# A change to a kernel

A Trainium2 kernel in raw Bass. Each change is traced through the code before it is run; then its result is given, and at the end why.

## The inputs

From the reference program:

~~~python
kernel_name = 'mk_perceiver_d1_seqx_r4_4e488f'
~~~

The reference program's inputs, by name, type and shape:

~~~text
x: float32 [64, 32, 256]
ctx_768: float32 [64, 257, 192]
mask_BxS_bf1: bool [64, 32]
mask_BxS2_bf1: bool [64, 257]
L0_xattn_Wq: float32 [256, 128]
L0_xattn_Wk: float32 [192, 128]
L0_xattn_Wv: float32 [192, 256]
L0_xattn_W_film_in: float32 [256, 512]
L0_xattn_b_film_in: float32 [512]
L0_xattn_W_film_out: float32 [256, 512]
L0_xattn_b_film_out: float32 [512]
L0_xattn_g_norm_in: float32 [256]
L0_xattn_b_norm_in: float32 [256]
L0_xattn_g_norm_out: float32 [256]
L0_xattn_b_norm_out: float32 [256]
L0_xattn_g_ffn: float32 [256]
L0_xattn_b_ffn: float32 [256]
L0_xattn_W1: float32 [256, 1024]
L0_xattn_b1: float32 [1024]
L0_xattn_W2: float32 [1024, 256]
L0_xattn_b2: float32 [256]
L0_xattn_log_dt: float32 [256]
L0_xattn_A_re: float32 [256, 64]
L0_xattn_A_im: float32 [256, 64]
L0_xattn_C_re: float32 [256, 64]
L0_xattn_C_im: float32 [256, 64]
L0_xattn_D_skip: float32 [256]
L0_xattn_mod_gate: float32 []
L0_attn_wq: float32 [256, 256]
L0_attn_wk: float32 [256, 256]
L0_attn_wv: float32 [256, 256]
L0_attn_wo: float32 [256, 256]
L0_ffn_w1: float32 [8, 256, 128]
L0_ffn_b1: float32 [8, 128]
L0_ffn_w2: float32 [8, 128, 256]
L0_ffn_b2: float32 [8, 256]
L0_ffn_centroids: float32 [8, 256]
L0_ffn_w_route: float32 [8, 256]
~~~

## The kernel

This version passes the check below. Parts that the changes do not touch are left out, as marked.

~~~python
from contextlib import ExitStack
import numpy as np
import concourse.bass as bass
from concourse import mybir
from concourse.alu_op_type import AluOpType as ALU
F32 = mybir.dt.float32
I32 = mybir.dt.int32
U8 = mybir.dt.uint8
ACT = mybir.ActivationFunctionType
AXX = mybir.AxisListType.X
ET = mybir.EngineType
NB, T, D = 64, 32, 256
G, DV = 257, 192
H, DH = 4, 32
TOPK, NS = 32, 64
HID, NE = 1024, 8
BT = 128 // T
# ... lines 18 to 35 left out
    def count(self, per, more):
        if self.static:
            v = per * (self.base + self.c) + more
            return v if v > 0 else None
        return self.base * per + (per * self.c + more)
    def half(self, per, more):
        if self.static:
            v = per * ((self.base + self.c) // 2) + more
            return v if v > 0 else None
        return self.base * (per // 2) + (per * (self.c // 2) + more)
def wait(eng, sem, value):
    if value is not None:
        eng.wait_ge(sem, value)
def wait_apart(eng, sem, value, passed):
    wait(eng, sem, value)
    if value is not None and not isinstance(value, int):
        eng.sem_inc(passed, 1)
def build(nc, d, out):
    with ExitStack() as ctx:
# ... lines 55 to 63 left out
        ident = sb("ident", [128, 128])
        sel = sb("sel", [128, T])
        block_mask = sb("block_mask", [128, BT, T])
        wq = sb("wq", [128, 2, 128])
        wk_pad = sb("wk_pad", [128, H, DV])
        film1 = sb("film1", [128, 4 * D])
        film2 = sb("film2", [65, 4 * D])
        w1 = sb("w1", [128, 2, HID])
# ... lines 72 to 75 left out
        gout = sb("gout", [128, D])
# ... lines 77 to 80 left out
        route = sb("route", [128, 2, 2 * NE])
        e_w1 = sb("e_w1", [128, 2, HID])
        e_w2 = expw[:, HID // 128:HID // 128 + NE, :]
        e_b1 = sb("e_b1", [128, NE])
# ... lines 85 to 91 left out
        ctx_n = [sb(f"ctx_n{i}", [128, BT, 2, DV]) for i in range(2)]
        ctx_l = [sb(f"ctx_l{i}", [128, DV]) for i in range(2)]
# ... lines 94 to 97 left out
        at = {"ang": 0}
# ... lines 99 to 111 left out
        qT = sb("qT", [128, 128])
        qk1 = sb("qk1", [128, BT, H, T])
        work = sb("work", [128, BT, G])
        expo = sb("expo", [128, BT, G])
        prob = sb("prob", [128, BT, G])
        am = sb("am", [128, G])
        qk2 = sb("qk2", [65, BT, H, T])
        top = sb("top", [128, BT, TOPK])
        nmax = sb("nmax", [128, BT])
        psum_row = sb("psum_row", [128, BT])
        rsum_row = sb("rsum_row", [128, BT])
        tm_tile = sb("tm_tile", [128, BT])
        wsel = sb("wsel", [128, BT, T])
        amT = sb("amT", [128, 2, 128])
        z = sb("z", [128, DV])
        zT1 = sb("zT1", [128, 128])
        zT2 = sb("zT2", [65, 128])
# ... lines 129 to 134 left out
        hT = over("ang", D)
        act1 = over("ang", HID // 128, 128)
        xt2 = over("ang", D)
        u_c = over("ang", D)
        xb_c = over("ang", D)
        x1 = over("ang", D)
        xl2 = over("ang", D)
# ... lines 142 to 145 left out
        x2 = [over("ang", D) for _ in range(2)]
        nmax_c = sb("nmax_c", [128, 1])
        p_c = sb("p_c", [128, T])
        sum_c = sb("sum_c", [128, 1])
        rsum_c = sb("rsum_c", [128, 1])
        pn_c = sb("pn_c", [128, T])
        pT_c = sb("pT_c", [128, T])
        pT_blk = sb("pT_blk", [128, BT, T])
        xl3 = over("ang", D)
        xT3 = over("ang", D)
        act2 = over("ang", NE, 128)
        acc = [over("ang", D) for _ in range(2)]
        dots = sb("dots", [128, 2 * NE])
        logit = sb("logit", [128, NE])
        best = sb("best", [128, NE])
        nbest = sb("nbest", [128, 1])
        e_d = sb("e_d", [128, NE])
        pg = sb("pg", [128, NE])
        sum_d = sb("sum_d", [128, 1])
        rsum_d = sb("rsum_d", [128, 1])
        gate = sb("gate", [128, NE])
        gateT = sb("gateT", [NE, 128])
        out_sb = [sb(f"out_sb{i}", [128, D]) for i in range(2)]
        bn = [sb(f"bn{i}", [128, 6]) for i in range(4)]
        mv = [sb(f"mv{i}", [128, 2]) for i in range(4)]
        var_in = [sb(f"var_in{i}", [128, 4]) for i in range(4)]
        rstd = [sb(f"rstd{i}", [128, 1]) for i in range(4)]
        nw_h = sb("nw_h", [128, 2 * NT])
        nw_t = sb("nw_t", [128, 2 * NT])
        inorm = sb("inorm", [128, 1])
# ... lines 176 to 211 left out
        S = [pb("S0"), pb("S1")]
        PA = pb("PA")
        B0, B1 = pb("B0"), pb("B1")
        C0 = pb("C0")
        D0, D1 = pb("D0"), pb("D1")
# ... lines 217 to 224 left out
        chains = {n: sem("self_" + n) for n in "tm g0 g1 g2 g3 len bn0 bn1 bn2 bn3 top taken u xhat xf logit best pg rsd yb rsc pn pT".split()}
        passed_v, passed_g = sem("passed_v"), sem("passed_g")
        ld_ctx = [sem("ld_ctx0"), sem("ld_ctx1")]
        st_out = [sem("st_out0"), sem("st_out1")]
# ... lines 229 to 242 left out
        def _(sp):
# ... lines 244 to 283 left out
            def step(a, b, c, dd):
                if a:
                    wait(sp, s["z_v"], a.count(1, -1))
                    at = ld_ctx[a.p]
# ... lines 288 to 316 left out
        def _(pool):
# ... lines 318 to 331 left out
            def chained(ops, done):
                ops = list(ops)
                for k, op in enumerate(ops):
# ... lines 335 to 339 left out
                    else:
                        ins.then_inc(s[done], 1)
            nc.gpsimd.memset(wk_pad[:, :, :], 0.0).then_inc(s["wk_zero"], 1)
            pool.wait_ge(s["wk_zero"], 1)
            nc.gpsimd.memset(qk2[64:65, :, :, :], 1.0).then_inc(s["ones_set"], 1)
            nc.gpsimd.memset(zT2[64:65, :], 1.0).then_inc(s["ones_set"], 1)
# ... lines 346 to 355 left out
            def chain(ops, done, name, tile):
                ops = list(ops)
                links = len(ops) - 1
                for k, op in enumerate(ops):
                    ins = op()
                    if k < links:
                        ins.then_inc(chains[name], 1)
                        wait_apart(pool, chains[name], tile.count(links, k + 1), passed_g)
                    else:
                        ins.then_inc(s[done], 1)
            def norm(k, tile):
                wait_apart(pool, s[f"st{k}_v"], tile.count(1, 1), passed_g)
                w, h, y, t = (var_in[k][:, i:i + 1] for i in range(4))
                v = mv[k][:, 1:2]
                chain([lambda: nc.gpsimd.tensor_scalar(h, v, EPS, -0.5, ALU.add, ALU.mult),
                       lambda: nc.gpsimd.tensor_scalar(w, v, EPS, None, ALU.add),
                       *newton(w, h, rstd[k][:, 0:1], t)], f"rs{k}_g", f"g{k}", tile)
            def length(tile):
                w, h, y, t = (var_in[3][:, i:i + 1] for i in range(4))
                v = mv[3][:, 1:2]
                wait_apart(pool, s["rs3_g"], tile.count(1, 1), passed_g)
                chain([lambda: nc.gpsimd.tensor_scalar(h, v, -0.5, None, ALU.mult),
                       *newton(v, h, y, t),
# ... lines 379 to 407 stand in the diff
            run(ET.Pool, step)
        @block.scalar
        def _(act):
            A = nc.scalar.activation
            def copy(dst, src, done):
                A(dst, src, ACT.Copy).then_inc(s[done], 1)
            def gelus(dst, half, bank, bias, mm, done, tile):
                wait(act, s[mm], tile.count(1, 1))
                for k in range(4 * half, 4 * half + 4):
                    ins = A(dst[:, k, :], bank[:, 128 * (k % 4):128 * (k % 4) + 128], ACT.Gelu, bias=bias[:, k:k + 1])
                ins.then_inc(s[done], 1)
            def step(a, b, c, dd):
                one = lambda t: t.count(1, 1)
                def exps(q):
                    wait(act, s["prob_v"], a.count(4, 0))
                    for k in range(2):
                        wait(act, s["nmax_v"], a.count(2, q + 1))
                        wait(act, s["mr1_v"], a.count(4, 2 * q + k + 1))
                        A(expo[:, 2 * q + k, :], S[k][:, 0:G], ACT.Exp, bias=nmax[:, 2 * q + k:2 * q + k + 1], scale=SCALE).then_inc(s["exp_a"], 1)
# ... lines 427 to 465 stand in the diff
                if dd:
                    wait(act, s["gT_mm"], one(dd))
                    copy(gateT[:, :], D0[0:NE, 384:512], "gT_a")
                if b:
                    wait(act, s["hT_mm"], one(b))
# ... lines 471 to 487 stand in the diff
            for j, power in enumerate(WEXP):
                A(ang[:, j, :], s4a[:, 1, :], ACT.Copy, scale=float(power)).then_inc(s["setup_mul"], 1)
            act.wait_ge(s["setup_mul"], NPOW)
            A(ang[:, NPOW:NPOW + NP, :], ang[:, 0:NP, :], ACT.Identity, scale=1 / TWO_PI, bias=phase[:, 0:1])
            A(ang[:, NPOW + NP:2 * NPOW, :], ang[:, NP:NPOW, :], ACT.Identity, scale=1 / TWO_PI, bias=phase[:, 1:2]).then_inc(s["setup_turn"], 1)
            for j, power in enumerate(WEXP):
                ins = A(expw[:, j, :], s4a[:, 0, :], ACT.Exp, scale=float(power))
            ins.then_inc(s["setup_exp"], 1)
# ... lines 496 to 498 left out
            A(ang[:, NP:NPOW, :], ang[:, NP:NPOW, :], ACT.Sin, bias=phase[:, 3:4]).then_inc(s["setup_sin"], 1)
# ... lines 500 to 507 left out
        def _(dve):
# ... lines 509 to 515 left out
            for t in range(NT):
                V.bn_stats(bn_x[:, t % 2, :], x_all[:, t, :]).then_inc(s["bn_v"], 1)
# ... lines 518 to 535 left out
            def setup_late():
# ... lines 537 to 588 left out
                wide = lambda v, n: v.rearrange("p (o b) -> p o b", o=1).broadcast_to([128, n, D])
# ... lines 590 to 601 left out
                V.tensor_scalar(qk_w[:, :, :].rearrange("p a b -> p (a b)"), C0[:, :], 0.25, None, ALU.mult).then_inc(s["b1_sb"], 1)
# ... lines 603 to 605 left out
                dve.wait_ge(s["cent_t"], 1)
                V.tensor_copy(route[:, :, NE:2 * NE], S[1][:, 0:2 * NE].rearrange("p (a b) -> p a b", a=2)).then_inc(s["qkw_sb"], 1)
                dve.wait_ge(s["kf_sb"], 1)
            def stats(k, src, tile, done):
                V.bn_stats(bn[k][:, :], src).then_inc(chains[f"bn{k}"], 1)
                wait_apart(dve, chains[f"bn{k}"], tile.count(1, 1), passed_v)
                V.bn_aggr(mv[k][:, :], bn[k][:, :]).then_inc(s[done], 1)
# ... lines 613 to 630 stand in the diff
                        else:
                            wait_apart(dve, chains["taken"], a.count(12, 6 * q + 2 * (r8 - 2) + k + 1), passed_v)
                        V.max(top[:, 2 * q + k, 8 * r8:8 * r8 + 8], work[:, 2 * q + k, :]).then_inc(chains["top"], 1)
# ... lines 634 to 640 stand in the diff
                        wait(dve, s["exp_a"], a.count(4, 2 * q + k + 1))
                        V.scalar_tensor_tensor(prob[:, 2 * q + k, :], work[:, 2 * q + k, :], TAKEN, expo[:, 2 * q + k, :], ALU.is_equal, ALU.mult,
                                               accum_out=psum_row[:, 2 * q + k:2 * q + k + 1]).then_inc(s["prob_v"], 1)
# ... lines 644 to 775 stand in the diff
                    following = Tile(a.base, a.c + 1)
                step(a, b, c, dd, following)
            norm_input(Tile(0, 0))
            step_on(*tiles(0, 0))
            setup_late()
            run(ET.DVE, step_on)
        @block.tensor
        def _(pe):
            MM, TR = nc.tensor.matmul, nc.tensor.transpose
            def transposes(dst, src, done):
                for k in range(2):
                    ins = TR(dst[:, 128 * k:128 * k + 128], src[:, 128 * k:128 * k + 128], ident[:, :])
                ins.then_inc(s[done], 1)
            def step(a, b, c, dd):
                one = lambda t: t.count(1, 1)
                def scores(k):
                    wait(pe, s["qk_a"], one(a))
                    if k == 0:
                        pe_ctx = a.half(N_CTX, N_CTX)
                        wait(pe, ld_ctx[a.p], pe_ctx)
                    if k >= 2:
                        wait(pe, s["mr1_v"], a.count(4, k - 1))
                        wait(pe, s["exp_a"], a.count(4, k - 1))
# ... lines 799 to 842 stand in the diff
                    wait(pe, s["exp_a"], a.count(4, 0))
                    for h in range(H):
# ... lines 845 to 850 stand in the diff
                        for k in range(2):
                            ins = MM(C0[:, D + 128 * m:D + 128 * m + 128], qk_w[:, k, 128 * m:128 * m + 128], xT2[:, 128 * k:128 * k + 128], start=k == 0, stop=k == 1)
# ... lines 853 to 864 stand in the diff
                        rows = slice(T * k, T * k + T)
                        for m in range(2):
# ... lines 867 to 898 stand in the diff
                        for j in range(4):
                            vals = v_c[:, :].rearrange("p (j2 j t) -> p j2 j t", j2=2, j=4)[:, :, j, :]
                            o = C0[T * j:T * j + T, D + 64 * k:D + 64 * k + 64].rearrange("p (a t) -> p a t", a=2)
# ... lines 902 to 924 stand in the diff
                        if k == 4:
# ... lines 926 to 957 stand in the diff
            pe.wait_ge(s["ld_film"], LD_FILM)
            for rows, m, (f_in, f_out) in ((slice(0, 128), 128, (B0, B1)), (slice(128, 192), 64, (D0, D1))):
                for f, bank in enumerate((f_in, f_out)):
                    for k in range(2):
# ... lines 962 to 967 stand in the diff
            ins.then_inc(s["b1_mm"], 1)
            for m in range(2):
                for k in range(2):
                    ins = MM(C0[:, m * D:m * D + D], awq[:, k, 128 * m:128 * m + 128], awk[:, k, :], start=k == 0, stop=k == 1)
            ins.then_inc(s["qkw_mm"], 1)
            pe.wait_ge(s["cent_n"], 1)
            pe.wait_ge(s["b1_sb"], 1)
            for k in range(2):
                ins = TR(S[1][:, NE * k:NE * k + NE], cent[:, 128 * k:128 * k + 128], ident[0:NE, 0:NE])
# ... lines 977 to 981 left out
            MM(D1[0:T, 0:D], one0[:, :], dskip[:, :], start=False, stop=True).then_inc(s["kt_mm"], 1)
# ... lines 983 to 990 left out
def _constants():
# ... lines 992 to 994 left out
    C, S = np.cos(ph), -np.sin(ph)
    one, alt, nil = np.ones((1, T)), ((-1.0) ** np.arange(T))[None], np.zeros((1, T))
# ... lines 997 to 1000 left out
    half = np.repeat([0.0, 1.0], NS)
# ... lines 1002 to 1006 left out
    return {
        "ident": np.eye(128, dtype=f),
        "sel": np.tile(np.eye(T, dtype=f), (H, 1)),
# ... lines 1010 to 1061 left out
~~~

## The check

Each version is built for the chip and then run in the instruction-level simulator with its race detector on. The run must end, and the outputs must be finite and agree with the reference within bounds. A version can fail by a data race, a semaphore race, a deadlock, NaN or inf, wrong values, a read of memory that it has not written, or a refusal by the build. The simulator fills memory that was never written with NaN and refuses most reads of bytes that still belong to an earlier tile.

## Change 1, to the kernel above

~~~diff
--- before.py
+++ after.py
@@ -379,29 +379,30 @@
                        lambda: nc.gpsimd.tensor_scalar(t, rstd[3][:, 0:1], w, y, ALU.mult, ALU.mult),
                        lambda: nc.gpsimd.tensor_scalar(inorm[:, :], t, float(D) ** -0.5, 1e12, ALU.mult, ALU.min)], "inorm_g", "len", tile)
             def step(a, b, c, dd):
-                if a:
-                    wait_apart(pool, s["am_mm"], a.count(1, 0), passed_g)
+                def weights(t, q):
+                    wait_apart(pool, chains["tm"], t.count(1, 1), passed_g)
+                    wait_apart(pool, s["rsum_v"], t.count(2, q + 1), passed_g)
+                    wait_apart(pool, s["am_mm"], t.count(1, 0), passed_g)
+                    for k in (2 * q, 2 * q + 1):
+                        nc.gpsimd.tensor_scalar(wsel[:, k, :], sel[:, :], rsum_row[:, k:k + 1], tm_tile[:, k:k + 1], ALU.mult, ALU.mult).then_inc(s["wsel_g"], 1)
+                if b:
+                    weights(b, 1)
+                if a:
                     nc.gpsimd.tensor_copy(tm_tile[:, :], text_m[:, bass.ds(a.n * BT, BT)]).then_inc(chains["tm"], 1)
+                if c:
+                    norm(2, c)
                 if b:
                     wait_apart(pool, s["x1_v"], b.count(1, 0), passed_g)
                     nc.gpsimd.tensor_tensor(xb_c[:, :], x_all[:, b.n, :], bout[:, :], ALU.add).then_inc(s["xb_g"], 1)
                     norm(0, b)
                     nc.gpsimd.tensor_tensor(xt_b[:, :], xt[:, :], b2[:, :], ALU.add).then_inc(s["xtb_g"], 1)
-                def weights(q):
-                    wait_apart(pool, chains["tm"], a.count(1, 1), passed_g)
-                    wait_apart(pool, s["rsum_v"], a.count(2, q + 1), passed_g)
-                    for k in (2 * q, 2 * q + 1):
-                        nc.gpsimd.tensor_scalar(wsel[:, k, :], sel[:, :], rsum_row[:, k:k + 1], tm_tile[:, k:k + 1], ALU.mult, ALU.mult).then_inc(s["wsel_g"], 1)
-                if a:
-                    weights(0)
+                if a:
+                    weights(a, 0)
                 if c:
                     norm(3, c)
                     length(c)
-                if a:
-                    weights(1)
                 if b:
                     norm(1, b)
-                    norm(2, b)
             step(*tiles(0, 0))
             pool.wait_ge(s["kf_sb"], 1)
             pool.wait_ge(s["ld_w"], LD_W)
@@ -427,39 +428,51 @@
                 if a:
                     wait(act, s["xT_mm"], one(a))
                     copy(xT[:, :], PA[:, 0:D], "xT_a")
+                if dd:
+                    wait(act, s["xT3_mm"], one(dd))
+                    copy(xT3[:, :], D0[:, 0:D], "xT3_a")
+                if a:
+                    wait(act, s["qT_mm"], one(a))
+                    copy(qT[:, :], PA[:, D:D + 128], "qT_a")
+                if dd:
+                    wait(act, s["lg_mm"], one(dd))
+                    copy(dots[:, :], D0[:, D:D + 2 * NE], "dots_a")
+                if a:
+                    wait(act, s["qk_mm"], one(a))
+                    A(qk1[:, :, :, :].rearrange("p b h t -> p h b t"), S[0][:, :].rearrange("p (h b t) -> p h b t", h=H, b=BT), ACT.Copy)
+                    A(qk2[0:64, :, :, :].rearrange("p b h t -> p h b t"), S[1][0:64, :].rearrange("p (h b t) -> p h b t", h=H, b=BT), ACT.Copy).then_inc(s["qk_a"], 1)
+                if b:
+                    wait(act, s["am_mm"], one(b))
+                    copy(am[:, :], PA[:, 0:G], "am_a")
+                if dd:
+                    wait(act, s["nbest_v"], one(dd))
+                    A(e_d[:, :], logit[:, :], ACT.Exp, bias=nbest[:, :]).then_inc(s["ed_a"], 1)
+                if b:
+                    wait(act, s["amT_mm"], one(b))
+                    copy(amT[:, :, :].rearrange("p a b -> p (a b)"), PA[:, 0:256], "amT_a")
+                if a:
+                    exps(0)
+                if b:
+                    wait(act, s["zT_mm"], one(b))
+                    A(zT1[:, :], PA[:, 256:384], ACT.Copy)
+                    A(zT2[0:64, :], PA[0:64, 384:512], ACT.Copy).then_inc(s["zT_a"], 1)
                 if c:
                     wait(act, s["xT2_mm"], one(c))
                     copy(xT2[:, :], C0[:, 0:D], "xT2_a")
-                if a:
-                    wait(act, s["qT_mm"], one(a))
-                    copy(qT[:, :], PA[:, D:D + 128], "qT_a")
-                if c:
                     wait(act, s["v_mm"], one(c))
                     A(xmT[:, :], C0[:, D:2 * D], ACT.Copy)
                     copy(v_c[:, :], C0[:, 0:D], "v_a")
                 if a:
-                    wait(act, s["qk_mm"], one(a))
-                    A(qk1[:, :, :, :].rearrange("p b h t -> p h b t"), S[0][:, :].rearrange("p (h b t) -> p h b t", h=H, b=BT), ACT.Copy)
-                    A(qk2[0:64, :, :, :].rearrange("p b h t -> p h b t"), S[1][0:64, :].rearrange("p (h b t) -> p h b t", h=H, b=BT), ACT.Copy).then_inc(s["qk_a"], 1)
-                if dd:
-                    wait(act, s["xT3_mm"], one(dd))
-                    copy(xT3[:, :], D0[:, 0:D], "xT3_a")
+                    exps(1)
                 if c:
                     wait(act, s["nmaxc_v"], one(c))
                     A(p_c[:, :], C0[:, D:D + T], ACT.Exp, bias=nmax_c[:, :], accum_out=sum_c[:, :]).then_inc(s["pc_a"], 1)
-                if dd:
-                    wait(act, s["lg_mm"], one(dd))
-                    copy(dots[:, :], D0[:, D:D + 2 * NE], "dots_a")
-                if a:
-                    exps(0)
                 if b:
                     wait(act, s["inv_mm"], one(b))
                     copy(yb[:, :], B0[:, D:2 * D], "y_a")
                 if dd:
-                    wait(act, s["nbest_v"], one(dd))
-                    A(e_d[:, :], logit[:, :], ACT.Exp, bias=nbest[:, :]).then_inc(s["ed_a"], 1)
-                if a:
-                    exps(1)
+                    gelus(act2, 0, D1, e_b1, "e1a_mm", "g2a_a", dd)
+                    gelus(act2, 1, D0, e_b1, "e1b_mm", "g2b_a", dd)
                 if c:
                     wait(act, s["r_mm"], one(c))
                     A(r_c[:, :, :, :].rearrange("p j b t -> p b j t"), C0[:, D:2 * D].rearrange("p (b j t) -> p b j t", b=BT, j=2), ACT.Copy).then_inc(s["r_a"], 1)
@@ -471,17 +484,6 @@
                     copy(hT[:, :], B0[:, 0:D], "hT_a")
                     gelus(act1, 0, B1, b1, "w1a_mm", "ga_a", b)
                     gelus(act1, 1, B0, b1, "w1b_mm", "gb_a", b)
-                if dd:
-                    gelus(act2, 0, D1, e_b1, "e1a_mm", "g2a_a", dd)
-                    gelus(act2, 1, D0, e_b1, "e1b_mm", "g2b_a", dd)
-                if a:
-                    wait(act, s["am_mm"], one(a))
-                    copy(am[:, :], PA[:, 0:G], "am_a")
-                    wait(act, s["amT_mm"], one(a))
-                    copy(amT[:, :, :].rearrange("p a b -> p (a b)"), PA[:, 0:256], "amT_a")
-                    wait(act, s["zT_mm"], one(a))
-                    A(zT1[:, :], PA[:, 256:384], ACT.Copy)
-                    A(zT2[0:64, :], PA[0:64, 384:512], ACT.Copy).then_inc(s["zT_a"], 1)
             act.wait_ge(s["ld_s4"], LD_S4)
             A(logdt[:, :], logdt[:, :], ACT.Exp).then_inc(s["setup_dt"], 1)
             act.wait_ge(s["setup_ang"], 1)
@@ -613,18 +615,18 @@
             def norm_input(t):
                 V.tensor_scalar(xln[t.p][:, :], x_all[:, t.n, :], mean_x[:, t.n, 0:1], rs_x[:, 0, bass.ds(t.n, 1)], ALU.subtract, ALU.mult).then_inc(s["xln_v"], 1)
                 V.tensor_scalar(xhat[t.p][:, :], x_all[:, t.n, :], mean_x[:, t.n, 0:1], rs_x[:, 1, bass.ds(t.n, 1)], ALU.subtract, ALU.mult).then_inc(chains["xhat"], 1)
-            TOP_AT = ((0, 2, 6, 8), (4, 10, 12, 14))
+            TOP_AT = ((0, 2, 4, 8), (6, 10, 12, 14))
             def step(a, b, c, dd, following):
                 one = lambda t: t.count(1, 1)
-                def first(q):
+                def first(a, q):
                     for k in range(2):
                         wait_apart(dve, s["sc_mm"], a.count(4, 2 * q + k + 1), passed_v)
                         V.max(top[:, 2 * q + k, 0:8], S[k][:, 0:G]).then_inc(chains["top"], 1)
-                    wait(dve, chains["top"], a.count(16, 4 * q + 2))
+                    wait(dve, chains["top"], a.count(16, TOP_AT[q][0] + 2))
                     V.tensor_scalar(nmax[:, 2 * q:2 * q + 2], top[:, 2 * q:2 * q + 2, 0], -SCALE, None, ALU.mult).then_inc(s["nmax_v"], 1)
                     for k in range(2):
                         V.match_replace(work[:, 2 * q + k, :], top[:, 2 * q + k, 0:8], S[k][:, 0:G], TAKEN).then_inc(s["mr1_v"], 1)
-                def top8(q, r8):
+                def top8(a, q, r8):
                     for k in range(2):
                         if r8 == 1:
                             wait_apart(dve, s["mr1_v"], a.count(4, 2 * q + k + 1), passed_v)
@@ -634,7 +636,7 @@
                     for k in range(2):
                         wait_apart(dve, chains["top"], a.count(16, TOP_AT[q][r8] + k + 1), passed_v)
                         V.match_replace(work[:, 2 * q + k, :], top[:, 2 * q + k, 8 * r8:8 * r8 + 8], work[:, 2 * q + k, :], TAKEN).then_inc(chains["taken"], 1)
-                def probs(q):
+                def probs(a, q):
                     wait(dve, s["am_mm"], a.count(1, 0))
                     for k in range(2):
                         wait(dve, chains["taken"], a.count(12, 6 * q + 4 + k + 1))
@@ -644,132 +646,147 @@
                     wait(dve, s["prob_v"], a.count(4, 2 * q + 2))
                     wait(dve, s["wsel_g"], a.count(4, 2 * q - 2))
                     V.reciprocal(rsum_row[:, 2 * q:2 * q + 2], psum_row[:, 2 * q:2 * q + 2]).then_inc(s["rsum_v"], 1)
+                def gated(ks):
+                    for k in ks:
+                        bank = (D1, D0)[k // 2 % 2][:, k % 2 * D:k % 2 * D + D]
+                        wait(dve, s["eo_mm"], dd.count(NE + 1, min(k // 2 * 2 + 2, NE + 1)))
+                        if k == 0:
+                            V.scalar_tensor_tensor(acc[0][:, :], bank, gate[:, 0:1], x2[dd.p][:, :], ALU.mult, ALU.add).then_inc(s["acc_v"], 1)
+                        elif k == 1:
+                            V.tensor_scalar(acc[1][:, :], bank, gate[:, 1:2], None, ALU.mult).then_inc(s["acc_v"], 1)
+                        else:
+                            wait(dve, s["acc_v"], dd.count(NE + 1, k - 1))
+                            if k < NE:
+                                V.scalar_tensor_tensor(acc[k % 2][:, :], bank, gate[:, k:k + 1], acc[k % 2][:, :], ALU.mult, ALU.add).then_inc(s["acc_v"], 1)
+                            else:
+                                V.tensor_tensor(acc[0][:, :], bank, acc[0][:, :], ALU.add).then_inc(s["acc_v"], 1)
+                if dd:
+                    wait(dve, s["rs3_g"], one(dd))
+                    V.tensor_scalar(xl3[:, :], x2[dd.p][:, :], mv[3][:, 0:1], rstd[3][:, 0:1], ALU.subtract, ALU.mult).then_inc(s["xl3_v"], 1)
+                if b:
+                    top8(b, 1, 3)
+                if c:
+                    wait(dve, s["rs1_g"], one(c))
+                    V.tensor_scalar(u_c[:, :], xt2[:, :], mv[1][:, 0:1], rstd[1][:, 0:1], ALU.subtract, ALU.mult).then_inc(chains["u"], 1)
+                if b:
+                    probs(b, 1)
+                if c:
+                    wait(dve, chains["u"], c.count(2, 1))
+                    V.tensor_tensor(u_c[:, :], u_c[:, :], gout[:, :], ALU.mult).then_inc(chains["u"], 1)
+                if dd:
+                    wait(dve, s["dots_a"], one(dd))
+                    wait(dve, s["inorm_g"], one(dd))
+                    V.scalar_tensor_tensor(logit[:, :], dots[:, NE:2 * NE], inorm[:, :], dots[:, 0:NE], ALU.mult, ALU.add).then_inc(chains["logit"], 1)
+                if c:
+                    wait(dve, chains["u"], c.count(2, 2))
+                    wait(dve, s["xb_g"], one(c))
+                    V.tensor_tensor(x1[:, :], u_c[:, :], xb_c[:, :], ALU.add).then_inc(s["x1_v"], 1)
+                if dd:
+                    wait_apart(dve, chains["logit"], one(dd), passed_v)
+                    V.max(best[:, :], logit[:, :]).then_inc(chains["best"], 1)
+                if c:
+                    wait_apart(dve, s["x1_v"], one(c), passed_v)
+                    V.bn_stats(bn[2][:, :], x1[:, :]).then_inc(chains["bn2"], 1)
+                if dd:
+                    wait(dve, chains["best"], one(dd))
+                    V.tensor_scalar(nbest[:, :], best[:, 0:1], -1.0, None, ALU.mult).then_inc(s["nbest_v"], 1)
+                if c:
+                    wait_apart(dve, chains["bn2"], one(c), passed_v)
+                    V.bn_aggr(mv[2][:, :], bn[2][:, :]).then_inc(s["st2_v"], 1)
+                if a:
+                    first(a, 0)
+                if dd:
+                    wait(dve, s["ed_a"], one(dd))
+                    V.scalar_tensor_tensor(pg[:, :], logit[:, :], best[:, 1:2], e_d[:, :], ALU.is_ge, ALU.mult, accum_out=sum_d[:, :]).then_inc(chains["pg"], 1)
+                if b:
+                    wait(dve, s["z_mm"], one(b))
+                    V.scalar_tensor_tensor(z[:, :], ctx_l[b.p][:, :], am[:, G - 1:G], PA[:, 0:DV], ALU.mult, ALU.add).then_inc(s["z_v"], 1)
+                if dd:
+                    wait(dve, chains["pg"], one(dd))
+                    V.reciprocal(rsum_d[:, :], sum_d[:, :]).then_inc(chains["rsd"], 1)
                 if c:
                     wait(dve, s["rs2_g"], one(c))
                     V.tensor_scalar(xl2[:, :], x1[:, :], mv[2][:, 0:1], rstd[2][:, 0:1], ALU.subtract, ALU.mult).then_inc(s["xl2_v"], 1)
                 if dd:
-                    wait(dve, s["rs3_g"], one(dd))
-                    V.tensor_scalar(xl3[:, :], x2[dd.p][:, :], mv[3][:, 0:1], rstd[3][:, 0:1], ALU.subtract, ALU.mult).then_inc(s["xl3_v"], 1)
+                    wait(dve, chains["rsd"], one(dd))
+                    V.tensor_scalar(gate[:, :], pg[:, :], rsum_d[:, :], None, ALU.mult).then_inc(s["gate_v"], 1)
+                if a:
+                    top8(a, 0, 1)
                 if b:
                     wait(dve, s["fin_mm"], one(b))
                     wait(dve, chains["xhat"], one(b))
                     V.tensor_tensor(xf[:, :], xhat[b.p][:, :], B0[:, 0:D], ALU.mult).then_inc(chains["xf"], 1)
                     wait(dve, chains["xf"], one(b))
                     V.tensor_tensor(xf[:, :], xf[:, :], B0[:, D:2 * D], ALU.add).then_inc(s["xf_v"], 1)
-                if c:
-                    wait(dve, s["s_mm"], one(c))
-                    V.reduce_max(nmax_c[:, :], C0[:, D:D + T], AXX, negate=True).then_inc(s["nmaxc_v"], 1)
+                if a:
+                    top8(a, 0, 2)
+                    first(a, 1)
                 if b:
                     wait(dve, s["fwd_mm"], one(b))
                     V.tensor_tensor(had[:, 0:2, :].rearrange("p a b -> p (a b)"), B1[:, :], kern_f[:, 0:2, :].rearrange("p a b -> p (a b)"), ALU.mult)
                     V.tensor_tensor(had[:, 2, :], B0[:, 0:D], kern_f[:, 2, :], ALU.mult).then_inc(s["had_v"], 1)
-                if a:
-                    first(0)
-                if dd:
-                    wait(dve, s["dots_a"], one(dd))
-                    wait(dve, s["inorm_g"], one(dd))
-                    V.scalar_tensor_tensor(logit[:, :], dots[:, NE:2 * NE], inorm[:, :], dots[:, 0:NE], ALU.mult, ALU.add).then_inc(chains["logit"], 1)
+                if c:
+                    wait(dve, s["s_mm"], one(c))
+                    V.reduce_max(nmax_c[:, :], C0[:, D:D + T], AXX, negate=True).then_inc(s["nmaxc_v"], 1)
+                if a:
+                    top8(a, 0, 3)
                 if c:
                     wait(dve, s["pc_a"], one(c))
                     V.reciprocal(rsum_c[:, :], sum_c[:, :]).then_inc(chains["rsc"], 1)
-                if dd:
-                    wait_apart(dve, chains["logit"], one(dd), passed_v)
-                    V.max(best[:, :], logit[:, :]).then_inc(chains["best"], 1)
-                if c:
-                    wait(dve, chains["rsc"], one(c))
-                    V.tensor_scalar(pn_c[:, :], p_c[:, :], rsum_c[:, :], None, ALU.mult).then_inc(chains["pn"], 1)
-                if dd:
-                    wait(dve, chains["best"], one(dd))
-                    V.tensor_scalar(nbest[:, :], best[:, 0:1], -1.0, None, ALU.mult).then_inc(s["nbest_v"], 1)
-                if c:
-                    wait_apart(dve, chains["pn"], one(c), passed_v)
-                    V.transpose(pT_c[:, :], pn_c[:, :]).then_inc(chains["pT"], 1)
-                if a:
-                    top8(0, 1)
-                if c:
-                    wait(dve, chains["pT"], one(c))
-                    V.tensor_tensor(pT_blk[:, :, :], pT_c[:, :].rearrange("p (o t) -> p o t", o=1).broadcast_to([128, BT, T]), block_mask[:, :, :], ALU.mult).then_inc(s["pt_v"], 1)
                 if b:
                     wait(dve, s["y_a"], one(b))
                     wait(dve, s["y_mm"], one(b))
                     V.tensor_tensor(yb[:, :], yb[:, :], B1[:, 0:D], ALU.mult).then_inc(chains["yb"], 1)
-                if dd:
-                    wait(dve, s["ed_a"], one(dd))
-                    V.scalar_tensor_tensor(pg[:, :], logit[:, :], best[:, 1:2], e_d[:, :], ALU.is_ge, ALU.mult, accum_out=sum_d[:, :]).then_inc(chains["pg"], 1)
+                if c:
+                    wait(dve, chains["rsc"], one(c))
+                    V.tensor_scalar(pn_c[:, :], p_c[:, :], rsum_c[:, :], None, ALU.mult).then_inc(chains["pn"], 1)
                 if b:
                     wait(dve, chains["yb"], b.count(2, 1))
                     V.tensor_tensor(yb[:, :], yb[:, :], B1[:, D:2 * D], ALU.add).then_inc(chains["yb"], 1)
-                if dd:
-                    wait(dve, chains["pg"], one(dd))
-                    V.reciprocal(rsum_d[:, :], sum_d[:, :]).then_inc(chains["rsd"], 1)
+                if c:
+                    wait_apart(dve, chains["pn"], one(c), passed_v)
+                    V.transpose(pT_c[:, :], pn_c[:, :]).then_inc(chains["pT"], 1)
                 if b:
                     wait(dve, chains["yb"], b.count(2, 2))
                     V.tensor_tensor(xt[:, :], yb[:, :], xln[b.p][:, :], ALU.add).then_inc(s["xt_v"], 1)
-                if dd:
-                    wait(dve, chains["rsd"], one(dd))
-                    V.tensor_scalar(gate[:, :], pg[:, :], rsum_d[:, :], None, ALU.mult).then_inc(s["gate_v"], 1)
-                if b:
-                    wait(dve, s["xt_v"], one(b))
+                if c:
+                    wait(dve, chains["pT"], one(c))
+                    V.tensor_tensor(pT_blk[:, :, :], pT_c[:, :].rearrange("p (o t) -> p o t", o=1).broadcast_to([128, BT, T]), block_mask[:, :, :], ALU.mult).then_inc(s["pt_v"], 1)
+                if b:
+                    wait_apart(dve, s["xt_v"], one(b), passed_v)
                     stats(0, xt[:, :], b, "st0_v")
                 if a:
-                    first(1)
-                    top8(0, 2)
+                    probs(a, 0)
+                    top8(a, 1, 1)
                 if c:
                     wait(dve, s["o2_mm"], one(c))
                     V.tensor_tensor(x2[c.p][:, :], x1[:, :], C0[:, 0:D], ALU.add).then_inc(s["x2_v"], 1)
                 if b:
                     wait(dve, s["rs0_g"], one(b))
                     V.tensor_scalar(hn[:, :], xt[:, :], mv[0][:, 0:1], rstd[0][:, 0:1], ALU.subtract, ALU.mult).then_inc(s["hn_v"], 1)
-                if c:
-                    wait(dve, s["x2_v"], one(c))
+                if dd:
+                    gated(range(0, 2))
+                if c:
+                    wait_apart(dve, s["x2_v"], one(c), passed_v)
                     stats(3, x2[c.p][:, :], c, "st3_v")
-                if a:
-                    top8(0, 3)
-                    probs(0)
-                    top8(1, 1)
-                    top8(1, 2)
-                    top8(1, 3)
-                    probs(1)
+                if dd:
+                    gated(range(2, 6))
+                if a:
+                    top8(a, 1, 2)
+                if dd:
+                    gated(range(6, NE + 1))
+                if following:
+                    norm_input(following)
+                if dd:
+                    wait(dve, s["acc_v"], dd.count(NE + 1, NE + 1))
+                    wait(dve, st_out[dd.p], dd.half(16, 0))
+                    V.tensor_tensor(out_sb[dd.p][:, :], acc[0][:, :], acc[1][:, :], ALU.add).then_inc(s["fin_v"], 1)
                 if b:
                     wait(dve, s["h2_mm"], one(b))
                     wait(dve, s["xtb_g"], one(b))
                     V.tensor_tensor(xt2[:, :], xt_b[:, :], B1[:, 0:D], ALU.add).then_inc(s["xt2_v"], 1)
-                    wait(dve, s["xt2_v"], one(b))
+                    wait_apart(dve, s["xt2_v"], one(b), passed_v)
                     stats(1, xt2[:, :], b, "st1_v")
-                def gated(ks):
-                    for k in ks:
-                        bank = (D1, D0)[k // 2 % 2][:, k % 2 * D:k % 2 * D + D]
-                        wait(dve, s["eo_mm"], dd.count(NE + 1, min(k // 2 * 2 + 2, NE + 1)))
-                        if k == 0:
-                            V.tensor_tensor(acc[0][:, :], x2[dd.p][:, :], bank, ALU.add).then_inc(s["acc_v"], 1)
-                        elif k == 1:
-                            V.tensor_scalar(acc[1][:, :], bank, gate[:, 0:1], None, ALU.mult).then_inc(s["acc_v"], 1)
-                        else:
-                            wait(dve, s["acc_v"], dd.count(NE + 1, k - 1))
-                            V.scalar_tensor_tensor(acc[k % 2][:, :], bank, gate[:, k - 1:k], acc[k % 2][:, :], ALU.mult, ALU.add).then_inc(s["acc_v"], 1)
-                if dd:
-                    gated(range(4))
-                if a:
-                    wait(dve, s["z_mm"], one(a))
-                    V.scalar_tensor_tensor(z[:, :], ctx_l[a.p][:, :], am[:, G - 1:G], PA[:, 0:DV], ALU.mult, ALU.add).then_inc(s["z_v"], 1)
-                if b:
-                    wait(dve, s["rs1_g"], one(b))
-                    V.tensor_scalar(u_c[:, :], xt2[:, :], mv[1][:, 0:1], rstd[1][:, 0:1], ALU.subtract, ALU.mult).then_inc(chains["u"], 1)
-                if following:
-                    norm_input(following)
-                if b:
-                    wait(dve, chains["u"], b.count(2, 1))
-                    V.tensor_tensor(u_c[:, :], u_c[:, :], gout[:, :], ALU.mult).then_inc(chains["u"], 1)
-                    wait(dve, chains["u"], b.count(2, 2))
-                    wait(dve, s["xb_g"], one(b))
-                    V.tensor_tensor(x1[:, :], u_c[:, :], xb_c[:, :], ALU.add).then_inc(s["x1_v"], 1)
-                    wait(dve, s["x1_v"], one(b))
-                    stats(2, x1[:, :], b, "st2_v")
-                if dd:
-                    gated(range(4, NE + 1))
-                    wait(dve, s["acc_v"], dd.count(NE + 1, NE + 1))
-                    wait(dve, st_out[dd.p], dd.half(16, 0))
-                    V.tensor_tensor(out_sb[dd.p][:, :], acc[0][:, :], acc[1][:, :], ALU.add).then_inc(s["fin_v"], 1)
             def step_on(a, b, c, dd):
                 following = None
                 if a and not (a.static and a.n == NT - 1):
@@ -799,44 +816,42 @@
                     bank = S[k % 2]
                     MM(bank[:, 0:G], qk1[:, k, :, :].rearrange("p h t -> p (h t)"), ctx_t1[a.p][:, k, :], start=True, stop=False)
                     MM(bank[:, 0:G], qk2[:, k, :, :].rearrange("p h t -> p (h t)"), ctx_t2[a.p][:, k, :], start=False, stop=True).then_inc(s["sc_mm"], 1)
-                def wide(halves, banks, w, xs, sems):
-                    for half in halves:
-                        for m in range(4):
-                            at = 128 * (4 * half + m)
-                            for k in range(2):
-                                ins = MM(banks[half][:, 128 * m:128 * m + 128], w[:, k, at:at + 128], xs[:, 128 * k:128 * k + 128], start=k == 0, stop=k == 1)
-                        ins.then_inc(s[sems[half]], 1)
+                def wide(half, bank, w, xs, done):
+                    for m in range(4):
+                        at = 128 * (4 * half + m)
+                        for k in range(2):
+                            ins = MM(bank[:, 128 * m:128 * m + 128], w[:, k, at:at + 128], xs[:, 128 * k:128 * k + 128], start=k == 0, stop=k == 1)
+                    ins.then_inc(s[done], 1)
                 def experts(ks):
                     for k in ks:
                         bank = (D1, D0)[k // 2 % 2][:, k % 2 * D:k % 2 * D + D]
-                        if k <= 1:
+                        if k == 0:
                             wait(pe, s["g2a_a"], one(dd))
                         elif k == 2:
-                            wait(pe, s["g2b_a"], one(dd))
+                            wait(pe, s["gT_a"], one(dd))
                         elif k >= 4 and k % 2 == 0:
                             wait(pe, s["acc_v"], dd.count(NE + 1, k - 2))
-                        if k == 0:
+                        if k == NE:
                             MM(bank, gateT[:, :], e_b2[:, :], start=True, stop=True).then_inc(s["eo_mm"], 1)
                         else:
-                            MM(bank, act2[:, k - 1, :], e_w2[:, k - 1, :], start=True, stop=True).then_inc(s["eo_mm"], 1)
-                if a:
-                    wait(pe, s["zT_a"], a.count(1, 0))
+                            MM(bank, act2[:, k, :], e_w2[:, k, :], start=True, stop=True).then_inc(s["eo_mm"], 1)
+                if a:
                     wait(pe, s["xln_v"], one(a))
                     transposes(PA, xln[a.p], "xT_mm")
-                if b:
-                    wait(pe, s["zT_a"], one(b))
-                    wait(pe, s["gb_a"], b.count(1, 0))
-                    MM(B0[:, :], zT1[:, :], film1[:, 0:512], start=True, stop=False)
-                    MM(B0[:, :], zT2[:, :], film2[:, 0:512], start=False, stop=True).then_inc(s["fin_mm"], 1)
+                if dd:
+                    wait(pe, s["xl3_v"], one(dd))
+                    wait(pe, s["acc_v"], dd.count(NE + 1, 0))
+                    transposes(D0, xl3, "xT3_mm")
                 if a:
                     wait(pe, s["xT_a"], one(a))
                     for k in range(2):
                         ins = MM(PA[:, D:D + 128], wq[:, k, :], xT[:, 128 * k:128 * k + 128], start=k == 0, stop=k == 1)
                     ins.then_inc(s["qT_mm"], 1)
-                if c:
-                    wait(pe, s["xl2_v"], one(c))
-                    wait(pe, s["x2_v"], c.count(1, 0))
-                    transposes(C0, xl2, "xT2_mm")
+                if dd:
+                    wait(pe, s["xT3_a"], one(dd))
+                    for k in range(2):
+                        ins = MM(D0[:, D:D + 2 * NE], xT3[:, 128 * k:128 * k + 128], route[:, k, :], start=k == 0, stop=k == 1)
+                    ins.then_inc(s["lg_mm"], 1)
                 if a:
                     wait(pe, s["qT_a"], one(a))
                     wait(pe, s["mr1_v"], a.count(4, 0))
@@ -845,6 +860,45 @@
                         MM(S[0][:, 128 * h:128 * h + 128], wk_pad[:, h, 0:128], qT[:, :], start=True, stop=True)
                         ins = MM(S[1][0:64, 128 * h:128 * h + 128], wk_pad[:, h, 128:DV], qT[:, :], start=True, stop=True)
                     ins.then_inc(s["qk_mm"], 1)
+                if dd:
+                    wait(pe, s["dots_a"], one(dd))
+                    wide(0, D1, e_w1, xT3, "e1a_mm")
+                if b:
+                    wait(pe, s["prob_v"], b.count(4, 4))
+                    wait(pe, s["wsel_g"], b.count(4, 4))
+                    for k in range(BT):
+                        ins = MM(PA[T * k:T * k + T, 0:G], wsel[:, k, :], prob[:, k, :], start=True, stop=True)
+                    ins.then_inc(s["am_mm"], 1)
+                if a:
+                    scores(0)
+                if b:
+                    wait(pe, s["am_a"], one(b))
+                    for k in range(2):
+                        ins = TR(PA[:, 128 * k:128 * k + 128], am[:, 128 * k:128 * k + 128], ident[:, :])
+                    ins.then_inc(s["amT_mm"], 1)
+                if a:
+                    scores(1)
+                if b:
+                    wait(pe, s["amT_a"], one(b))
+                    for k in range(BT):
+                        for m in range(2):
+                            ins = MM(PA[T * k:T * k + T, 0:DV], amT[:, m, T * k:T * k + T], ctx_n[b.p][:, k, m, :], start=m == 0, stop=m == 1)
+                    ins.then_inc(s["z_mm"], 1)
+                if dd:
+                    wide(1, D0, e_w1, xT3, "e1b_mm")
+                if b:
+                    wait(pe, s["z_v"], one(b))
+                    TR(PA[:, 256:384], z[:, 0:128], ident[:, :])
+                    TR(PA[0:64, 384:512], z[:, 128:DV], ident[:, :]).then_inc(s["zT_mm"], 1)
+                if c:
+                    wait(pe, s["xl2_v"], one(c))
+                    wait(pe, s["x2_v"], c.count(1, 0))
+                    transposes(C0, xl2, "xT2_mm")
+                if b:
+                    wait(pe, s["zT_a"], one(b))
+                    wait(pe, s["gb_a"], b.count(1, 0))
+                    MM(B0[:, :], zT1[:, :], film1[:, 0:512], start=True, stop=False)
+                    MM(B0[:, :], zT2[:, :], film2[:, 0:512], start=False, stop=True).then_inc(s["fin_mm"], 1)
                 if c:
                     wait(pe, s["xT2_a"], one(c))
                     for m in range(2):
@@ -853,12 +907,16 @@
                     for k in range(2):
                         ins = MM(C0[:, 0:D], xT2[:, 128 * k:128 * k + 128], wv_w[:, k, :], start=k == 0, stop=k == 1)
                     ins.then_inc(s["v_mm"], 1)
+                if a:
+                    scores(2)
                 if b:
                     wait(pe, s["xf_v"], one(b))
                     wait(pe, s["xt2_v"], b.count(1, 0))
                     for k, bank in enumerate((B1[:, 0:D], B1[:, D:2 * D], B0[:, 0:D])):
                         ins = MM(bank, dft_x[:, k, :], xf[:, :], start=True, stop=True)
                     ins.then_inc(s["fwd_mm"], 1)
+                if a:
+                    scores(3)
                 if c:
                     wait(pe, s["v_a"], one(c))
                     for k in range(BT):
@@ -867,32 +925,18 @@
                             cols = slice(128 * m + T * k, 128 * m + T * k + T)
                             ins = MM(C0[rows, D:D + T], xmT[:, cols], xT2[:, cols], start=m == 0, stop=m == 1)
                     ins.then_inc(s["s_mm"], 1)
-                if a:
-                    scores(0)
-                    scores(1)
-                if dd:
-                    wait(pe, s["xl3_v"], one(dd))
-                    wait(pe, s["acc_v"], dd.count(NE + 1, 0))
-                    transposes(D0, xl3, "xT3_mm")
                 if b:
                     wait(pe, s["had_v"], one(b))
                     for k in range(3):
                         ins = MM(B0[:, D:2 * D], dft_y[:, k, :], had[:, k, :], start=k == 0, stop=k == 2)
                     ins.then_inc(s["inv_mm"], 1)
-                if dd:
-                    wait(pe, s["xT3_a"], one(dd))
-                    for k in range(2):
-                        ins = MM(D0[:, D:D + 2 * NE], xT3[:, 128 * k:128 * k + 128], route[:, k, :], start=k == 0, stop=k == 1)
-                    ins.then_inc(s["lg_mm"], 1)
-                if b:
                     MM(B1[:, :], zT1[:, :], film1[:, 512:1024], start=True, stop=False)
                     MM(B1[:, :], zT2[:, :], film2[:, 512:1024], start=False, stop=True).then_inc(s["y_mm"], 1)
-                if a:
-                    scores(2)
-                    scores(3)
-                if dd:
-                    wait(pe, s["dots_a"], one(dd))
-                    wide((0,), (D1, D0), e_w1, xT3, ("e1a_mm", "e1b_mm"))
+                if dd:
+                    experts(range(0, 2))
+                    wait(pe, s["g2b_a"], one(dd))
+                    wait(pe, s["gate_v"], one(dd))
+                    TR(D0[0:NE, 384:512], gate[:, :], ident[:, :]).then_inc(s["gT_mm"], 1)
                 if c:
                     wait(pe, s["pt_v"], one(c))
                     for k in range(BT):
@@ -902,23 +946,27 @@
                             ins = MM(o, pT_blk[:, k, :], vals, start=True, stop=True)
                     ins.then_inc(s["r_mm"], 1)
                 if dd:
-                    wait(pe, s["gate_v"], one(dd))
-                    TR(D0[0:NE, 384:512], gate[:, :], ident[:, :]).then_inc(s["gT_mm"], 1)
+                    experts(range(2, 4))
                 if c:
                     wait(pe, s["r_a"], one(c))
                     for k in range(2):
                         ins = MM(C0[:, 0:D], r_c[:, k, :, :].rearrange("p b t -> p (b t)"), wo_w[:, k, :], start=k == 0, stop=k == 1)
                     ins.then_inc(s["o2_mm"], 1)
-                if dd:
-                    wait(pe, s["gT_a"], one(dd))
-                    wide((1,), (D1, D0), e_w1, xT3, ("e1a_mm", "e1b_mm"))
                 if b:
                     wait(pe, s["hn_v"], one(b))
+                    wait(pe, s["xt_v"], one(b))
                     transposes(B0, hn, "hT_mm")
+                if dd:
+                    experts(range(4, 6))
+                if b:
                     wait(pe, s["hT_a"], one(b))
-                    wide((0, 1), (B1, B0), w1, hT, ("w1a_mm", "w1b_mm"))
-                if dd:
-                    experts(range(0, 4))
+                    wide(0, B1, w1, hT, "w1a_mm")
+                if dd:
+                    experts(range(6, 8))
+                if b:
+                    wide(1, B0, w1, hT, "w1b_mm")
+                if dd:
+                    experts(range(8, NE + 1))
                 if b:
                     wait(pe, s["ga_a"], one(b))
                     for k in range(HID // 128):
@@ -926,32 +974,6 @@
                             wait(pe, s["gb_a"], one(b))
                         ins = MM(B1[:, 0:D], act1[:, k, :], w2[:, k, :], start=k == 0, stop=k == HID // 128 - 1)
                     ins.then_inc(s["h2_mm"], 1)
-                if a:
-                    wait(pe, s["prob_v"], a.count(4, 4))
-                    wait(pe, s["wsel_g"], a.count(4, 4))
-                    for k in range(BT):
-                        ins = MM(PA[T * k:T * k + T, 0:G], wsel[:, k, :], prob[:, k, :], start=True, stop=True)
-                    ins.then_inc(s["am_mm"], 1)
-                    wait(pe, s["am_a"], one(a))
-                    for k in range(2):
-                        ins = TR(PA[:, 128 * k:128 * k + 128], am[:, 128 * k:128 * k + 128], ident[:, :])
-                    ins.then_inc(s["amT_mm"], 1)
-                if dd:
-                    experts(range(4, 6))
-                if a:
-                    wait(pe, s["amT_a"], one(a))
-                    for k in range(BT):
-                        for m in range(2):
-                            ins = MM(PA[T * k:T * k + T, 0:DV], amT[:, m, T * k:T * k + T], ctx_n[a.p][:, k, m, :], start=m == 0, stop=m == 1)
-                    ins.then_inc(s["z_mm"], 1)
-                if dd:
-                    experts(range(6, 8))
-                if a:
-                    wait(pe, s["z_v"], one(a))
-                    TR(PA[:, 256:384], z[:, 0:128], ident[:, :])
-                    TR(PA[0:64, 384:512], z[:, 128:DV], ident[:, :]).then_inc(s["zT_mm"], 1)
-                if dd:
-                    experts(range(8, NE + 1))
             pe.wait_ge(s["ld_cent"], LD_CENT)
             pe.wait_ge(s["ones_set"], 2)
             step(*tiles(0, 0))
@@ -962,6 +984,8 @@
                         ins = MM(bank[0:m, :], wvT[:, k, rows], wff[:, k, f * 512:f * 512 + 512], start=k == 0, stop=k == 1)
             ins.then_inc(s["film_mm"], 1)
             pe.wait_ge(s["ld_w"], LD_W)
+            pe.wait_ge(s["mr1_v"], 4)
+            pe.wait_ge(s["exp_a"], 4)
             for m in range(HID // 128):
                 for k in range(2):
                     ins = MM(S[0][:, m:m + 1], w1[:, k, 128 * m:128 * m + 128], bffn[:, k:k + 1], start=k == 0, stop=k == 1)
~~~

### Trace

1. The hunks in order.
 - Pool: `weights` takes a tile. `weights(b, 1)` opens the step, the `tm_tile` copy follows, and `norm(2, c)` replaces `norm(2, b)`.
 - ACT: the copies of `am`, `amT`, `zT1` and `zT2` move from `a` to `b`, and the `dd` work moves earlier.
 - DVE: `TOP_AT` changes. `top8(1, 3)`, `probs(1)` and `z` move to `b`, and the u/x1/st2 group moves to `c`. `gated` now uses `gate[:, 0:1]` at k = 0 and adds the bias at k = NE.
 - PE: `experts` puts the `e_b2` product last. `gT_mm` moves after `experts(range(0, 2))`, the PA work moves to `b`, and the entry wait on `zT_a` goes.
 - PE setup: waits for `mr1_v` 4 and `exp_a` 4 are added.

2. Does `TOP_AT = ((0, 2, 4, 8), (6, 10, 12, 14))` match the new order of `chains["top"]`? Per tile: first(0) gives 1,2; top8(0,1) 3,4; top8(0,2) 5,6; first(1) 7,8; top8(0,3) 9,10; top8(1,1) 11,12; top8(1,2) 13,14. In the next step top8(b,1,3) gives 15,16, ahead of first(a,0), which begins the next sixteen. The offsets agree. `taken` still runs 1 to 12 in (q, r8) order, so `6 * q + 4 + k + 1` gives 5,6 and 11,12.

3. Can tile a overwrite buffers that b still needs? For `prob[0:2]`, `probs(a, 0)` waits for `am_mm` at `a.count(1, 0)`, which is b's product. For `expo`, `exps` waits for `prob_v` at `a.count(4, 0)`, which includes `probs(b, 1)`. For `nmax`, `probs(b, 1)` has already waited for b's fourth `exp_a`. `work[2:4]` is rewritten by first(a, 1), after `wait(dve, s["prob_v"], a.count(4, 2 * q + 2))` inside b's call. These are held.

4. Pool. `weights(b, 1)` reads `tm_tile`, and the next instruction overwrites it with tile a's column, where the removed line waited for `am_mm`. This is a write after a read on one engine. The Trainium skill's GPSIMD page says that each core serves its own 16 partitions of every instruction, and both instructions address the same partitions per core, so each core reads its rows before it writes them. `wsel[2:4]` waits for the am product before b's, and `wsel[0:2]` waits for b's own.

5. PA. Removed: `wait(pe, s["zT_a"], a.count(1, 0))` ahead of `transposes(PA, ...)`. The previous step's PE stream still has `wait(pe, s["zT_a"], one(b))` before `fin_mm`, and that increment follows every read of PA by its tile. Within the step, `xT_a` precedes the q product and `qT_a` precedes qk and am; then `am_a`, `amT_a`, `z_v` and `zT_a` separate the stages. S is covered by `mr1_v` and `exp_a` before qk. In the prologue the new `pe.wait_ge(s["mr1_v"], 4)` and `exp_a` waits cover the setup use of S[0].

6. Is there a cycle at the head? Pool waits for `rsum_v` from `probs(b, 1)`. DVE reaches it with `rs3_g` and `rs1_g` from the previous Pool step. PE's am product then needs Pool's wsel. ACT copies am before it waits for `nbest_v`, so PE reaches scores(1) and DVE reaches first(a, 0). `amT_a` follows `ed_a`, and `nbest_v` precedes first(a, 0). Pool's norm(2, c) gets `st2_v` before DVE asks for `rs2_g`. No cycle appears.

7. D0 and D1. `wide(0, D1)` and `wide(1, D0)` follow `dots_a`. `experts(0, 1)` write D1 after `g2a_a`. Then `g2b_a`, `gate_v` and the transpose into `D0[0:NE, 384:512]` follow; k = 2 waits for `gT_a`; k = 4, 6, 8 wait for `acc_v` 2, 4, 6 of the tile. k = 8 lands in D1[:, 0:256] and `gated` waits for nine. The banks are kept apart.

8. Who orders `gate` before its first reader? It is written by `V.tensor_scalar(gate[:, :], pg[:, :], rsum_d[:, :], ...).then_inc(s["gate_v"], 1)`. It is read in `gated(range(0, 2))` by `V.scalar_tensor_tensor(acc[0][:, :], bank, gate[:, 0:1], ...)` and, at k = 1, through `gate[:, 1:2]`. The only wait before k = 0 is `eo_mm` at `dd.count(9, 2)`.
 In the old code PE computed k = 0 from `gateT`, after `gT_a`, after `gate_v`, so two `eo_mm` increments implied a finished gate. Now `experts(range(0, 2))` stands before `wait(pe, s["gate_v"], one(dd))` and needs only `g2a_a`. That comes from `e1a_mm`, which follows `dots_a`. ACT's `ed_a` exponent also precedes those gelus, but it depends on `nbest_v`, not on `gate_v`. In a step that holds only dd, nothing in the eo_mm chain includes the gate write.

9. Do other DVE waits close it? In a full step, yes: after gate comes `wait(dve, chains["xf"], one(b))`, met only by an instruction issued after gate on the same engine. The Trainium skill's TensorE page calls the DVE queue strict FIFO, and the kernel relies on that order for `had`, whose first write carries no increment. With c present, the `rsc`, `pn` and `pT` waits do the same.
 Now the last trip. dd reads `rs3_g` at the head of DVE's step, while `norm(3, c)` comes late in Pool's, so a tile is dd at least one step after it was c. For the last tile that step has no a, b or c. DVE then issues: `rsd` wait, gate write, `eo_mm` wait, read of `gate[:, 0:1]`. No instruction stands between write and read, and no wait is met by the write.

10. Does adjacency on one queue suffice? The Trainium skill's VectorE page says that it does not: a per-partition scalar operand used by the very next op was read stale without a semaphore. The kernel itself waits on `chains["pg"]` and `chains["rsd"]` for the same kind of pair. k = 0 is therefore an unordered read of bytes being written.

11. Remaining places. `x1` reads `xb_c` from Pool's previous step, and Pool rewrites it after `x1_v`. `gated` at k = NE adds D1 with `acc_v` 7 waited for, which is the k = 6 write of acc[0]. The final add waits for all nine. The loader's `z_v` at `a.count(1, -1)` asks for tiles up to two back, now finished one step earlier than needed. The loop bounds are left out and are not needed for step 9.

12. The forecast is a data race on `gate` in the drain step holding only dd: the write and the scalar read on the vector engine lose their ordering because `eo_mm` 2 no longer implies `gate_v`. Timing may still give right numbers, but a race detector that follows semaphores should report it. No earlier certain fault was found.

Verdict before the run: it fails with a data race (chance of passing: 17 in 100).

### Result

The version failed with a data race.

~~~text
RaceCondition: Single-core race (core 0)
WRITE(tm_tile) without proper synchronization with prior op READ(tm_tile) which is Pool instruction #40, but this WRITE is only synchronized with Pool instructions through #39.
Prior Instruction I-345 :  PL TensorScalarPtr wait:S[rsum_v]>=1 out=[dt.float32@wsel_set:[[128, 128], [1, 32]]] in=[dt.float32@sel_set:[[32, 128], [1, 32]], dt.float32@rsum_row_set:[[4, 128], [1, 1]], dt.float32@tm_tile_set:[[4, 128], [1, 1]]] op0=AluOpType.mult reverse0=False op1=AluOpType.mult reverse1=False apply_transpose=False is_tensor_scalar_addr=False is_scalar_tensor_tensor=False is_tensor_tensor_scan=False negate_second_output=False  update:S[wsel_g]++1
Current Instruction I-353 :  PL TensorCopy out=[dt.float32@tm_tile_set:[[4, 128], [1, 4]]] in=[dt.float32@text_m_set+4:[[64, 128], [1, 4]]]  update:S[self_tm]++1
~~~

## Trying a fix

I-345 is the k = 0 read of `tm_tile` in tile 0's `weights(a, 0)`. I-353 copies tile 1's column into `tm_tile` one step later. Pool is known complete only through #39, likely tile 0's copy, met through `chains["tm"]`; the read is #40. The change removed the copy's `am_mm` wait, which implied four `wsel_g` increments. The wait inside `weights(b, 1)` asks `b.count(1, 0)`, nothing for tile 0, and its own two reads also stay open. Step 4 trusted queue order. The copy must wait for all four reads of each earlier tile: `wsel_g` at `a.count(4, 0)`. Restoring `am_mm` there could deadlock: PE may need tile a's transposes first. Step 8's `gate` read lacks completion of a same-engine write in the same way, so it gets a `gate_v` wait.

~~~diff
--- before.py
+++ after.py
@@ -389,4 +389,5 @@
                     weights(b, 1)
                 if a:
+                    wait_apart(pool, s["wsel_g"], a.count(4, 0), passed_g)
                     nc.gpsimd.tensor_copy(tm_tile[:, :], text_m[:, bass.ds(a.n * BT, BT)]).then_inc(chains["tm"], 1)
                 if c:
@@ -652,4 +653,5 @@
                         wait(dve, s["eo_mm"], dd.count(NE + 1, min(k // 2 * 2 + 2, NE + 1)))
                         if k == 0:
+                            wait(dve, s["gate_v"], one(dd))
                             V.scalar_tensor_tensor(acc[0][:, :], bank, gate[:, 0:1], x2[dd.p][:, :], ALU.mult, ALU.add).then_inc(s["acc_v"], 1)
                         elif k == 1:
~~~

For tile 1 the copy waits for `wsel_g` 4: two increments from `weights(a, 0)` and two from `weights(b, 1)`, all issued earlier on Pool, so no cycle arises. Later increments follow the wait. The `gate_v` wait is met by the earlier gate write and covers k = 0 and k = 1. The counts look safe; the remaining risk is another ordering that the large reordering lost and this first report hid, perhaps in a partly filled step. Chance of passing: 77 in 100.

The patched version passed the check.

The run confirms that the `wsel_g` wait cures the `tm_tile` race; the patched version was not run on a chip. The `gate_v` hunk was not tested alone. The copy gives up its overlap with the last reads. The first try's "could deadlock" is unfounded: PE needs nothing that Pool issues after the copy to reach tile b's am product. So `am_mm` at `a.count(1, 0)` there would also serve, with more order than needed.

## Why change 1 failed

The message decides it: for the checker, Pool program order alone does not order the pair. Before the change the copy waited for `am_mm`, which PE raises only after `wsel_g` 4.

The GPSIMD page says a core starts its share of the next instruction after finishing its own. All operands here span 128 partitions from the same start, so likely only the checker objects, and the added `wsel_g` wait likely serves only the checker (not run on a chip).

The trace in hindsight. The outcome was reached by a wrong cause: the trace blamed `gate`, the message names `tm_tile`. Step 4 decided it. It closed the overwrite with "each core reads its rows before it writes them", which speaks of the chip and not of the checker's semaphore order. It also looked only at `weights(b, 1)`, while the reported read is `weights(a, 0)`.

The last sentence of step 12, "No earlier certain fault was found", passes over the reported fault, which is met in the second step.

The `gate` doubt of steps 8 to 10 is not settled by the runs: the patched version adds `wait(dve, s["gate_v"], one(dd))`, and no run had the first wait without it. The dd-only step in step 9 rests partly on the left-out `run`.

To carry over. When a wait is moved from before an overwrite into a helper, check that the overwrite still waits on a semaphore raised by the last readers, for compute readers also by a later compute instruction of their engine, or by an instruction that itself waited for them, or that on one queue an explicit drain stands between, even on the same Pool queue; the checker here did not accept program order.
